# A change to a kernel

A Trainium2 kernel in raw Bass. Each change is traced through the code before it is run; then its result is given, and at the end why.

## The inputs

From the reference program:

~~~python
kernel_name = 'mk_prb_d1_jaxref_r8_6bd542'
~~~

The reference program's inputs, by name, type and shape:

~~~text
L0_attn_x: float32 [8, 512, 128]
L0_attn_delta: float32 [128, 2, 1]
L0_attn_alpha: float32 [128, 2, 1]
L0_attn_beta: float32 [128, 2, 1]
L0_attn_gamma: float32 [128, 2]
L0_attn_omega: float32 [128]
L0_ffn_Wg: float32 [4, 128, 4]
L0_ffn_bg: float32 [4, 4]
L0_ffn_W1: float32 [4, 128, 512]
L0_ffn_b1: float32 [4, 512]
L0_ffn_W2: float32 [4, 512, 128]
L0_ffn_b2: float32 [4, 128]
~~~

## The kernel

This version passes the check below. Parts that the changes do not touch are left out, as marked.

~~~python
from contextlib import ExitStack
from collections import namedtuple
import concourse.bass as bass
from concourse import mybir
F32 = mybir.dt.float32
F32R = mybir.dt.float32r
BF16 = mybir.dt.bfloat16
I32 = mybir.dt.int32
ALU = mybir.AluOpType
ACT = mybir.ActivationFunctionType
AX_X = mybir.AxisListType.X
P = 128
E = 4
R = 4
FC = 4
BLK = 512
HALF = 256
TILES = 4
GROUPS = 2
NB = 4
NT = NB * TILES
GT = NB * BLK
CLASSES = 6
EXTRAS = 5
LAG = 3
ZR = 4
YR = 2
WR = 3
GR = 4
TR = 4
RW = 133
ID_COL = 128
GATE_COL = 129
LN_EPS = 1e-05
RSQRT_MAGIC = 0x5F3759DF
NEWTON = 3
RSQRT_STEPS = 3 + 3 * NEWTON
EMA_STEPS = 7
CH = 256
ZERO_GATE = NB * E * BLK
PHASES = [(0, 0), (1, 0), (0, 1), (1, 1), (0, 2), (1, 2), (0, 3), (1, 3)]
PAIRS = [(0, 1), (0, 2), (0, 3), (1, 3), (2, 3), (1, 2)]
SORTED_JOBS = [("F", 0), ("F", 1), ("X", 0), ("X", 1), ("F", 2), ("X", 2), ("F", 3), ("X", 3), ("F", 4),
               ("X", 4), ("F", 5), ("F", 6), ("F", 7)]
Job = namedtuple("Job", "p g kind i b e n")
def job_list():
    jobs, first = [], []
    for p, (g, r) in enumerate(PHASES):
        first.append(len(jobs))
        if p == 0:
            jobs += [Job(p, g, "D", i, i // E, i % E, BLK) for i in range(NB * E)]
        else:
            jobs += [Job(p, g, kind, i, i // 2 if kind == "F" else None, None, BLK if kind == "F" else HALF)
                     for kind, i in SORTED_JOBS]
    return jobs, first
JOBS, FIRST = job_list()
DENSE = FIRST[1]
NJ = len(JOBS)
STEPS = FC * NJ
FINAL_PHASES = (6, 7)
def hi_on_dve(s):
    job, c = JOBS[s // FC], s % FC
    return c % 2 == 1 if job.kind == "X" else job.kind == "D" and c == 3 and s // FC % 2 == 1
def at(p, j, c):
    return FIRST[p] + j, c
def places():
    t = {("N", 0): (-1, 0), ("N", 1): (1, 1), ("N", 2): (1, 3), ("N", 3): (2, 1),
         ("N", 4): (4, 3), ("N", 5): (5, 1), ("N", 6): (5, 3), ("N", 7): (6, 1),
         ("P", 0, 0): (10, 1), ("P", 0, 1): (11, 1), ("P", 0, 2): (13, 1), ("P", 0, 3): at(1, 1, 0)}
    for b in range(NB):
        t["G", 0, b] = [(0, 1), (4, 1), (5, 2), (6, 0)][b]
    for b in range(NB):
        t["I", 1, b] = [(14, 0), (14, 1), (14, 3), (15, 1)][b]
    for p in range(1, 8):
        t["G", p, 0] = (15, 2) if p == 1 else at(p - 1, 11, 1)
        t["P", p, 0] = at(p, 11, 2)
        t["P", p, 1] = at(p, 11, 3)
        t["P", p, 2] = at(p, 12, 2)
        t["P", p, 3] = at(p + 1, 1, 0) if p < 7 else (NJ, 0)
        if p >= 2:
            for b in range(NB):
                t["I", p, b] = at(p - 1, *[(9, 2), (10, 0), (10, 2), (11, 0)][b])
    for c in range(16):
        p, k = 1 + c // 3, c % 3
        t["A", c] = at(p, *[(7, 1), (10, 1), (12, 0)][k])
    return dict(sorted(t.items(), key=lambda kv: kv[1]))
T_AT = places()
T_TURN = {name: n for n, name in enumerate(T_AT)}
def later(place, steps):
    s = place[0] * FC + place[1] + steps
    return s // FC, s % FC
S_AT = {}
for _name, _at in T_AT.items():
    if _name[0] in "NI" and _name != ("N", 0):
        S_AT[_name] = later(_at, 1)
    elif _name[0] == "P" and _name[1] not in FINAL_PHASES:
        S_AT[_name] = later(_at, 0)
S_AT = dict(sorted(S_AT.items(), key=lambda kv: kv[1]))
S_TURN = {("N", 0): 0} | {name: n + 1 for n, name in enumerate(S_AT)}
L_AT = {name: later(place, 4 if name[0] == "N" else 3) for name, place in S_AT.items() if name[0] in "NP"}
L_AT = dict(sorted(L_AT.items(), key=lambda kv: kv[1]))
L_TURN = {("N", 0): 0} | {name: n + 1 for n, name in enumerate(L_AT)}
Gate = namedtuple("Gate", "key g r b0 nb start")
GATES = [Gate(("N", 0), 0, 0, 0, 1, None), Gate(("N", 1), 0, 0, 1, 1, (2, 3)), Gate(("N", 2), 0, 0, 2, 2, (4, 0)),
         Gate(("N", 4), 1, 0, 0, 2, (7, 0)), Gate(("N", 6), 1, 0, 2, 2, (8, 0))]
for _p in range(6):
    _g, _r = PHASES[_p]
    GATES.append(Gate(("P", _p, 0), _g, _r + 1, 0, 2, (14, 2) if _p == 0 else at(_p, 12, 3)))
    GATES.append(Gate(("P", _p, 2), _g, _r + 1, 2, 2, at(_p + 1, 2, 1)))
G_TURN = {gate.key: n for n, gate in enumerate(GATES)}
def gate_of(name):
    for n, gate in enumerate(GATES):
        if gate.key[:-1] == name[:-1] and gate.key[-1] <= name[-1] < gate.key[-1] + gate.nb:
            return n
    raise KeyError(name)
RANK_AT = {p: (9, 2) if p == 1 else at(p - 1, 4, 0) for p in range(1, 8)}
LAST_GATE = {p: G_TURN["N", 6] if p == 1 else G_TURN["P", p - 2, 2] for p in range(1, 8)}
G_EVENTS = [name for name in T_AT if name[0] == "G"]
MISC = [((-1, 0), 1, "logits", ("N", 0)), ((-1, 1), 0, "gates", 0)]
# ... lines 120 to 123 left out
MISC = [(kind, key) for _, _, kind, key in sorted(MISC, key=lambda entry: entry[:2])]
def misc_before(kind, key, other):
    return sum(k == other for k, _ in MISC[:MISC.index((kind, key))])
EMA_AT = [[(4, 0), (4, 1), (4, 2), (4, 3), (6, 0), (6, 2)], [(6, 3), (8, 0), (8, 1), (8, 2), (8, 3), (10, 0)],
          [(10, 1), (10, 2), (10, 3), (11, 0), (11, 1), (11, 3)]]
EMA_TANH_AT = [(6, 1), (9, 0), (11, 2)]
TABLE_AT = [(7, 0), (7, 2), (8, 0), (9, 0)]
TABLE_STEPS = 19
GATE_STEPS = 10
CLASS_STEPS = 3
SCATTERS_A_STEP = 2
CT = {"hhi": (0, 8), "hlo": (8, 16), "mid": (16, 20), "number": (20, 25), "row": (25, 33), "pair": (33, 45),
      "holds": (45, 69), "extra": (69, 165), "one": (165, 197)}
def ema_and_routed_ffn_kernel(nc, x, delta, alpha, beta, gamma, omega, Wg, bg, W1, b1, W2, b2, out):
    B, T, H = x.shape
    F = W1.shape[2]
    N = delta.shape[1]
    EMA_SCALE = (1.0 / N) ** 0.5
    ROWS = E * FC + E + 1
    assert (B, T, H, F, N) == (GROUPS * NB, BLK, P, FC * P, 2)
    x_v = x.rearrange("b (t p) h -> p b t h", p=P)
    out_v = out.rearrange("b (t p) h -> b p t h", p=P)
    out_rows = out.rearrange("b t h -> (b t) h")
    with ExitStack() as ctx:
        def sb(name, shape, dt=F32):
            return ctx.enter_context(nc.sbuf_tensor(name, shape, dt))
        def ps(name, shape):
            return ctx.enter_context(nc.psum_tensor(name, shape, F32))
        def sem(name):
            return ctx.enter_context(nc.semaphore(name))
        x_tok = sb("x_tok", [P, B * TILES, H])
        xn_T = sb("xn_T", [P, B * T])
# ... lines 156 to 159 left out
        sorted_rows = [nc.dram_tensor(f"sorted_rows{g}", [GT, RW], F32, kind="Internal").ap() for g in range(GROUPS)]
        gate_rows = [nc.dram_tensor(f"gate_rows{g}", [ZERO_GATE + HALF], F32, kind="Internal").ap()
# ... lines 162 to 229 left out
        ema_q = sb("ema_q", [P, N])
        ema_c = sb("ema_c", [P, 3, N])
        omega_half = sb("omega_half", [P, 1])
        q_tab = sb("q_tab", [P, N, 1 + CH])
        zeros = sb("zeros", [P, 1 + CH])
        ema = sb("ema", [P, N, 1 + CH])
        pre = sb("pre", [P, CH])
        pre_tanh = sb("pre_tanh", [P, CH])
        attn = sb("attn", [P, 2, CH])
        warm = sb("warm", [P, 1])
        z = ps("z", [P, ZR, BLK])
# ... lines 241 to 246 left out
        total_ps = misc[:, 352:352 + CLASSES]
        omega_col = cols[:, E * FC + E:ROWS]
        x_in = [sem(f"x_in{n}") for n in range(4)]
        w1_in = [sem(f"w1_in{e}") for e in range(E)]
# ... lines 251 to 277 left out
        ema_exp = sem("ema_exp")
        ema_chain = sem("ema_chain")
        q_ready = sem("q_ready")
        state_copied = sem("state_copied")
# ... lines 282 to 288 left out
        added = sem("added")
        spare_full = sem("spare_full")
        spare_free = sem("spare_free")
        cur_hi_ready = sem("cur_hi_ready")
        cur_ready = sem("cur_ready")
        logits_full = sem("logits_full")
        logits_taken = sem("logits_taken")
        gate_step = sem("gate_step")
        gap_done = sem("gap_done")
        gate_arg_done = sem("gate_arg_done")
        tanh_done = sem("tanh_done")
        gate_ready = sem("gate_ready")
        class_step = sem("class_step")
        member_ready = sem("member_ready")
        rank_full = sem("rank_full")
        rank_step = sem("rank_step")
        rank_taken = sem("rank_taken")
        position_ready = sem("position_ready")
        ident_ready = sem("ident_ready")
        table_step = sem("table_step")
        table_ready = sem("table_ready")
        ema_step = sem("ema_step")
        pre_tanh_done = sem("pre_tanh_done")
        def wait(eng, s, value):
            if value > 0:
                eng.wait_ge(s, value)
        def block_cols(b):
            return slice(b * BLK, (b + 1) * BLK)
        def tiles_of(b, nb=1):
            return slice(b * TILES, (b + nb) * TILES)
        def w1(job, c):
            w = w_all[:, job.e] if job.kind == "D" else w_job[:, slot(job)]
            return w[:, c * P:(c + 1) * P], w[:, F + c * P:F + (c + 1) * P]
        def w2(job, c):
            w = w_all[:, job.e] if job.kind == "D" else w_job[:, slot(job)]
            return w[:, 2 * F + c * P:2 * F + (c + 1) * P], w[:, 3 * F + c * P:3 * F + (c + 1) * P]
        def slot(job):
            return (FIRST[job.p] + turn_in_phase(job) - DENSE) % WR
        def turn_in_phase(job):
            return SORTED_JOBS.index((job.kind, job.i))
        def uses(j):
            return (j - DENSE) // WR + 1
        def hi_count(s, on_dve):
            return sum(hi_on_dve(n) == on_dve for n in range(s + 1))
        def block_done(p, b):
            return E * (b + 1) if p == 0 else FIRST[p] + (10, 10, 11, 13)[b]
        def where(name):
            if name[0] == "N":
                return name[1] // NB, name[1] % NB
            return PHASES[name[1]][0], name[2]
        def gate_stores(n):
            return n + 1 + sum(NB - 1 for name in G_EVENTS[:n + 1] if name[1] > 0)
        def tables_before(n):
            return sum(LAST_GATE[p] < n for p in range(1, 8))
        block = ctx.enter_context(nc.Block())
        @block.sync
        def _(sp):
            def load_w2(e):
                sp.dma_start(w2_raw[:, e].rearrange("p (c h) -> p c h", h=H),
                             W2[e].rearrange("(c p) h -> p c h", p=P)).then_inc(w2_in[e], 16)
# ... lines 349 to 360 left out
            def from_table(p, k, top):
                sp.reg_load(number, table_i[p % 2][0:1, k:k + 1])
                return sp.snap(number, min_val=0, max_val=top)
            def job_weights(j):
                job = JOBS[j]
# ... lines 366 to 373 left out
                if j >= DENSE + WR:
                    sp.wait_ge(z_full, FC * (j - WR + 1))
                sp.dma_start(w_job[:, n, 0:2 * F].bitcast(F32),
                             w_all[:, bass.ds(e, 1), 0:2 * F].rearrange("p o f -> p (o f)").bitcast(F32)
# ... lines 378 to 387 left out
            def gates_out(name):
                n = G_EVENTS.index(name)
                b0, nb = (name[2], 1) if name[1] == 0 else (0, NB)
                sp.wait_ge(spare_free, T_TURN[name] + 1)
                for b in range(b0, b0 + nb):
                    k = (b - b0) * TILES
                    sp.dma_start(gate_rows[PHASES[name[1]][0]][b * E * BLK:(b + 1) * E * BLK]
                                 .rearrange("(e t p) -> t e p", e=E, p=P),
                                 gate_T[k:k + TILES, :].rearrange("t (e p) -> t e p", e=E)).then_inc(gate_rows_out, 16)
                sp.wait_ge(gate_rows_out, 16 * gate_stores(n))
            def broadcast_gate(j):
                job = JOBS[j]
                wait(sp, combined, j - GR + 1)
                if job.kind == "D":
                    start = (job.b * E + job.e) * BLK
                elif job.kind == "F":
                    start = from_table(job.p, 8 + job.i, ZERO_GATE - BLK)
                else:
                    start = from_table(job.p, 26 + job.i, ZERO_GATE)
                src = gate_rows[job.g][start:start + BLK] if job.kind == "D" else gate_rows[job.g][bass.ds(start, job.n)]
                sp.dma_start(gate_bc[:, j % GR, 0:job.n], src.partition_broadcast(P)).then_inc(gate_bc_in[j % GR], 16)
            def store_x(b):
                sp.wait_ge(spare_free, T_TURN["A", 2 * b + 1] + 1)
                sp.dma_start(out_v[b], x_tok[:, tiles_of(b), :]).then_inc(x_stored, 16)
            sp.wait_ge(consts, 5)
# ... lines 413 to 430 left out
        def _(pool):
# ... lines 432 to 445 left out
            def split_weights(e, second, hi_here):
                raw, raw_in = (w2_raw, w2_in) if second else (w1_raw, w1_in)
                hi = w_all[:, e, 2 * F * second:2 * F * second + F]
                lo = w_all[:, e, 2 * F * second + F:2 * F * (second + 1)]
                if hi_here:
                    pool.wait_ge(raw_in[e], 16)
                    pool.tensor_copy(hi, raw[:, e]).then_inc(w_hi, 1)
                pool.wait_ge(w_hi, 2 * e + second + 1)
                pool.tensor_tensor(lo, raw[:, e], hi.bitcast(F32), ALU.subtract).then_inc(w_lo, 1)
# ... lines 455 to 457 left out
            def row_parts():
                pool.wait_ge(w_lo, 2 * E)
                for g in range(GROUPS):
                    pool.iota(ident_i[g][:], pattern=[[P, NT]], base=g * GT, channel_multiplier=1
                              ).then_inc(row_consts, 1)
                    pool.memset(rows[g][:, :, GATE_COL:RW], 0.0).then_inc(row_consts, 1)
                    pool.wait_ge(row_consts, 3 * g + 2)
                    pool.tensor_copy(rows[g][:, :, ID_COL:ID_COL + 1].rearrange("p t o -> p (t o)"),
                                     ident_i[g][:]).then_inc(row_consts, 1)
# ... lines 467 to 479 left out
            def part(name):
                return ct[0:1, CT[name][0]:CT[name][1]]
            def count_up(out_ap, pattern, base):
                pool.iota(out_ap, pattern=pattern, base=base, channel_multiplier=0,
                          allow_small_or_imprecise_dtypes=True).then_inc(table_consts, 1)
# ... lines 485 to 503 left out
            def scan_multiplier():
                pool.wait_ge(consts, 5)
                pool.wait_ge(q_ready, 1)
                for n in range(N):
                    pool.tensor_scalar(q_tab[:, n, :], zeros[:], ema_q[:, n:n + 1], None, ALU.add).then_inc(consts, 1)
                pool.wait_ge(consts, 5 + N)
                pool.memset(q_tab[:, :, 0:1], 0.0).then_inc(q_ready, 1)
            def ln_apply(b):
                pool.wait_ge(rstd_step, RSQRT_STEPS * (2 if b < 4 else 3))
                for t in range(TILES):
                    n = b * TILES + t
                    ins = pool.tensor_scalar(rows[b // NB][:, n % NT, 0:H], x_tok[:, n, :], mv[:, n, 0:1],
                                             rstd[:, n:n + 1], ALU.subtract, ALU.mult)
                ins.then_inc(xn_ready, 1)
            def state_copy(b):
                pool.wait_ge(spare_free, T_TURN["N", b] + 1)
                pool.tensor_copy(state[0][:, block_cols(b)], xn_T[:, block_cols(b)]).then_inc(state_copied, 1)
            def split_lo(name):
                g, b = where(name)
                src = xn_T[:, name[1] * BLK:(name[1] + 1) * BLK] if name[0] == "N" else state[g][:, block_cols(b)]
                pool.wait_ge(cur_hi_ready, S_TURN[name] + 1)
                pool.tensor_tensor(cur_lo[g][:, block_cols(b)], src, cur_hi[g][:, block_cols(b)].bitcast(F32),
                                   ALU.subtract).then_inc(cur_ready, 1)
            half_at = pool.alloc_register("half_at")
            def add(j):
                job = JOBS[j]
                if job.kind == "X":
                    if job.i == 0:
                        pool.wait_ge(table_ready, job.p)
                    pool.reg_load(half_at, table_i[job.p % 2][0:1, 21 + job.i:22 + job.i])
                    cols_at = bass.ds(pool.snap(half_at, min_val=0, max_val=GT - HALF), HALF)
                else:
                    cols_at = block_cols(job.b)
                pool.wait_ge(combined, j + 1)
                wait(pool, added, j)
                if job.kind == "D":
                    pool.wait_ge(state_copied, job.b + 1)
                pool.tensor_tensor(state[job.g][:, cols_at], state[job.g][:, cols_at], weighted[:, j % TR, 0:job.n],
                                   ALU.add).then_inc(added, 1)
            def scatter(p, t):
                g = PHASES[p][0]
                if t == 0:
                    pool.wait_ge(position_ready, p)
                    pool.wait_ge(gate_ready, LAST_GATE[p] + 1)
                    if p == 1:
                        pool.wait_ge(xn_ready, B)
                        pool.wait_ge(row_consts, 6)
                    else:
                        pool.wait_ge(spare_free, T_TURN["P", p - 2, NB - 1] + 1)
                pool.indirect_dma_start(sorted_rows[g], bass.IndirectOffsetOnAxis(ap=position_i[g][:, t:t + 1], axis=0),
                                        rows[g][:, t, :], None).then_inc(scattered, 16)
            def load_sorted(p):
                g = PHASES[p][0]
                pool.wait_ge(scattered, 16 * NT * p)
                for b in range(NB):
                    pool.dma_start(rows[g][:, tiles_of(b), :],
                                   sorted_rows[g][b * BLK:(b + 1) * BLK].rearrange("(t p) w -> p t w", p=P)
                                   ).then_inc(row_in[b], 16)
            def finish(p, b):
                g = PHASES[p][0]
                if b == 0:
                    pool.wait_ge(ident_ready, p - 5)
                    pool.wait_ge(x_stored, 16 * B)
                pool.wait_ge(spare_free, T_TURN["P", p, b] + 1)
                for t in range(b * TILES, (b + 1) * TILES):
                    pool.indirect_dma_start(out_rows, bass.IndirectOffsetOnAxis(ap=ident_i[g][:, t:t + 1], axis=0),
                                            rows[g][:, t, 0:H], None, compute_op=ALU.add).then_inc(out_done, 16)
            state_copy(0)
            for j in range(NJ):
                for c in range(FC):
                    if c == 2 and j > 0:
                        add(j - 1)
                    if (j, c) == (0, 0):
# ... lines 577 to 584 left out
                    if (j, c) == (4, 1):
                        sort_consts()
                    if (j, c) == (6, 3):
                        job_consts()
                    for name, when in S_AT.items():
                        if when == (j, c):
                            if name[0] == "N" and name[1] < NB:
                                state_copy(name[1])
                            split_lo(name)
                    for p in range(1, 8):
                        for t in range(NT):
                            if later(RANK_AT[p], 3 + t // SCATTERS_A_STEP) == (j, c):
                                scatter(p, t)
                        if (j, c) == ((12, 3) if p == 1 else at(p - 1, 7, 0)):
                            load_sorted(p)
                    for p in FINAL_PHASES:
                        for b in range(NB):
                            if later(T_AT["P", p, b], 2) == (j, c):
                                finish(p, b)
            add(NJ - 1)
            for b in range(NB):
                if later(T_AT["P", 7, b], 2) >= (NJ, 0):
                    finish(7, b)
            pool.wait_ge(out_done, 16 * B * TILES)
        @block.scalar
        def _(act):
            act.dma_start(w1_raw[:, 0], W1[0]).then_inc(w1_in[0], 16)
            for n, v in enumerate((delta, alpha)):
                act.dma_start(ema_in[:, n, :], v.rearrange("d n o -> d (n o)")).then_inc(ema_coef_in, 16)
            act.dma_start(side[0:E * FC, :], b1.rearrange("e (c p) -> (e c) p", p=P)).then_inc(side_in, 16)
            act.dma_start(side[E * FC:E * FC + E, :], b2).then_inc(side_in, 16)
            act.dma_start(side[E * FC + E:ROWS, :], omega.rearrange("(o p) -> o p", o=1)).then_inc(side_in, 16)
            def split_weights_hi(e):
                act.wait_ge(w1_in[e], 16)
                nc.scalar.copy(w_all[:, e, 0:F], w1_raw[:, e]).then_inc(w_hi, 1)
                act.wait_ge(w2_in[e], 16)
                nc.scalar.copy(w_all[:, e, 2 * F:3 * F], w2_raw[:, e]).then_inc(w_hi, 1)
            def from_spare(name):
                act.wait_ge(spare_full, T_TURN[name] + 1)
                if name == ("N", 0):
                    act.wait_ge(cur_ready, 1)
                g, b = where(name)
                if name[0] == "N":
                    dst = xn_T[:, name[1] * BLK:(name[1] + 1) * BLK]
                    src = spare[:]
                elif name[0] == "I":
                    dst, src = state[g][:, block_cols(b)], spare[:]
                elif name[0] == "G":
                    n = G_EVENTS.index(name)
                    wait(act, gate_rows_out, 16 * gate_stores(n - 1))
                    nt = TILES if name[1] == 0 else NT
                    dst, src = gate_T[0:nt, :], spare[0:nt, :]
# ... lines 637 to 640 left out
            split_weights_hi(0)
            act.wait_ge(ema_coef_in, 16 * 2)
            nc.scalar.activation(ema_e[:], ema_in[:, 0:2, :], ACT.Exp, scale=-1.0).then_inc(ema_exp, 1)
            act.wait_ge(consts, 2)
            nc.scalar.activation(warm[:], ident[:, 0:1], ACT.Gelu_apprx_tanh)
            act.wait_ge(side_psum, 1)
            nc.scalar.copy(cols[:], misc[:, 0:ROWS]).then_inc(cols_ready, 1)
            split_weights_hi(1)
            from_spare(("N", 0))
            act.wait_ge(cols_ready, 1)
            nc.scalar.copy(b_all[:, :, 0:FC], cols[:, 0:E * FC].rearrange("p (e c) -> p e c", c=FC)).then_inc(b_ready, 1)
            nc.scalar.copy(b_all[:, :, FC:FC + 1].rearrange("p e o -> p (e o)"),
                           cols[:, E * FC:E * FC + E]).then_inc(b_ready, 1)
            act.wait_ge(b_ready, 2)
            def gate_tanh_of(n):
                gate = GATES[n]
                act.wait_ge(gate_arg_done, n + 1)
                nc.scalar.activation(gate_tanh[:, tiles_of(gate.b0, gate.nb), :],
                                     gate_arg[:, tiles_of(gate.b0, gate.nb), :], ACT.Tanh).then_inc(tanh_done, 1)
            def attention_tanh(c):
                act.wait_ge(ema_step, EMA_STEPS * (c + 1))
                nc.scalar.activation(pre_tanh[:], pre[:], ACT.Tanh).then_inc(pre_tanh_done, 1)
            for j, job in enumerate(JOBS):
                for c in range(FC):
                    s = FC * j + c
                    zs = z[:, s % ZR, 0:job.n]
                    if c == 0 and job.kind != "D":
                        act.wait_ge(job_b_in[slot(job)], 16 * uses(j))
                    bias = b_all[:, job.e, c:c + 1] if job.kind == "D" else b_job[:, slot(job), c:c + 1]
                    act.wait_ge(z_full, s + 1)
                    nc.scalar.activation(zs, zs, ACT.Gelu_apprx_tanh, bias=bias).then_inc(gelu_done, 1)
                    if not hi_on_dve(s):
                        act.wait_ge(gelu_done, s + 1)
                        nc.scalar.copy(h_hi[:, s % ZR, 0:job.n], zs).then_inc(hi_act, 1)
                    if s == 0:
                        gate_tanh_of(0)
                    for name, when in T_AT.items():
                        if name[0] != "A" and name != ("N", 0) and when == (j, c):
                            from_spare(name)
                    for n, gate in enumerate(GATES):
                        if n > 0 and later(gate.start, 4) == (j, c):
                            gate_tanh_of(n)
                    for chunk in range(16):
                        if at(1 + chunk // 3, *EMA_TANH_AT[chunk % 3]) == (j, c):
                            attention_tanh(chunk)
            from_spare(("P", 7, NB - 1))
        @block.vector
        def _(dve):
            def ln_stats(b):
                n0 = b * TILES
                for t in range(n0, n0 + TILES):
                    ins = dve.bn_stats(bn[:, t, :], x_tok[:, t, :])
                ins.then_inc(stats, 1)
                dve.wait_ge(stats, 2 * b + 1)
                for t in range(n0, n0 + TILES):
                    ins = dve.bn_aggr(mv[:, t, :], bn[:, t, :])
                ins.then_inc(stats, 1)
            def ln_rsqrt(k, b0, nb):
                here = tiles_of(b0, nb)
                n0 = RSQRT_STEPS * k
                dve.wait_ge(stats, 2 * (b0 + nb))
                dve.tensor_scalar(var_eps[:, here], mv[:, here, 1], LN_EPS, None, ALU.add).then_inc(rstd_step, 1)
                dve.wait_ge(rstd_step, n0 + 1)
                dve.tensor_scalar(half_bits[:, here], var_eps[:, here].bitcast(I32), 1, None,
                                  ALU.logical_shift_right).then_inc(rstd_step, 1)
                dve.wait_ge(rstd_step, n0 + 2)
# ... lines 707 to 730 left out
            dve.tensor_tensor(wg_split[:, :, 1, :], wg_raw[:], wg_split[:, :, 0, :].bitcast(F32),
                              ALU.subtract).then_inc(wg_ready, 1)
            dve.wait_ge(spare_full, 1)
            dve.tensor_copy(cur_hi[0][:, 0:BLK], spare[:]).then_inc(cur_hi_ready, 1)
            dve.wait_ge(cur_hi_ready, 1)
# ... lines 736 to 740 left out
            def ema_coefficients():
                dve.wait_ge(ema_exp, 1)
                dve.wait_ge(ema_out_in, 32)
                dve.tensor_scalar(ema_s[:], ema_e[:], 1.0, None, ALU.add).then_inc(ema_chain, 1)
                dve.wait_ge(ema_chain, 1)
                dve.reciprocal(ema_e[:], ema_s[:]).then_inc(ema_chain, 1)
                dve.wait_ge(ema_chain, 2)
                dve.tensor_tensor(ema_pa[:], ema_e[:, 0, :], ema_e[:, 1, :], ALU.mult).then_inc(ema_chain, 1)
                dve.wait_ge(ema_chain, 3)
                dve.tensor_scalar(ema_q[:], ema_pa[:], -1.0, 1.0, ALU.mult, ALU.add).then_inc(q_ready, 1)
                dve.tensor_tensor(ema_c[:, 0, :], ema_e[:, 0, :], ema_in[:, 2, :], ALU.mult).then_inc(ema_chain, 1)
                dve.tensor_scalar(ema_c[:, 1, :], ema_in[:, 3, :], EMA_SCALE, 0.5, ALU.mult,
                                  ALU.mult).then_inc(ema_chain, 1)
                dve.wait_ge(ema_chain, 5)
                dve.tensor_tensor(ema_c[:, 2, :], ema_c[:, 0, :], ema_c[:, 1, :], ALU.mult).then_inc(ema_chain, 1)
                dve.wait_ge(cols_ready, 1)
                dve.tensor_scalar(omega_half[:], omega_col, 0.5, None, ALU.mult).then_inc(ema_chain, 1)
            def gates(n, part):
                key, g, r, b0, nb, _ = GATES[n]
# ... lines 760 to 766 left out
                if part == 0:
                    dve.wait_ge(logits_full, misc_before("gates", n, "logits"))
                    wait(dve, rank_full, misc_before("gates", n, "ranks"))
                    bias = bg_bc[:, r:r + 1, :].broadcast_to([P, nt, E])
                    dve.tensor_tensor(lg[:, here, :], logit_ps[g][:, here, 0, :], bias, ALU.add).then_inc(gate_step, 1)
# ... lines 772 to 774 left out
                if part == 1:
                    dve.wait_ge(logits_taken, n + 1)
                    wait(dve, table_ready, tables_before(n))
                    dve.tensor_reduce(top1[:, here], lg[:, here, :], AX_X, ALU.max).then_inc(gate_step, 1)
                    dve.tensor_tensor(beats, other, mine, ALU.is_gt).then_inc(gate_step, 1)
# ... lines 780 to 804 left out
            def gate_weights(n):
                key, g, r, b0, nb, _ = GATES[n]
                here = tiles_of(b0, nb)
                if n in (0, 3):
                    dve.wait_ge(row_consts, 3 * g + 3)
                dve.wait_ge(tanh_done, n + 1)
                dve.scalar_tensor_tensor(out=rows[g][:, here, GATE_COL:GATE_COL + E], in0=gate_tanh[:, here, :],
                                         scalar=1.0, in1=half_sel[:, here, :], op0=ALU.add,
                                         op1=ALU.mult).then_inc(gate_ready, 1)
            def classes(n):
                here = tiles_of(GATES[n].b0, GATES[n].nb)
                nt = GATES[n].nb * TILES
                def chosen(e0, e1):
                    return half_sel[:, here, e0:e1].rearrange("p t e -> p e t")
                dve.scalar_tensor_tensor(out=member[:, 0:3, here], in0=chosen(0, 1).broadcast_to([P, 3, nt]), scalar=4.0,
                                         in1=chosen(1, 4), op0=ALU.mult, op1=ALU.mult).then_inc(class_step, 1)
                dve.scalar_tensor_tensor(out=member[:, 3:5, here], in0=chosen(3, 4).broadcast_to([P, 2, nt]), scalar=4.0,
                                         in1=chosen(1, 3), op0=ALU.mult, op1=ALU.mult).then_inc(class_step, 1)
                dve.scalar_tensor_tensor(out=member[:, 5:6, here], in0=chosen(1, 2), scalar=4.0,
                                         in1=chosen(2, 3), op0=ALU.mult, op1=ALU.mult).then_inc(class_step, 1)
            def count_members(p):
                if p == 1:
                    dve.wait_ge(table_consts, 7)
                dve.wait_ge(class_step, CLASS_STEPS * 2 * p)
                dve.tensor_tensor_scan(so_far[:].rearrange("p c t -> p (c t)"), restart[:].rearrange("p c t -> p (c t)"),
                                       member[:].rearrange("p c t -> p (c t)"), 0.0, ALU.mult,
                                       ALU.add).then_inc(member_ready, 1)
# ... lines 832 to 851 left out
            def const(name):
                return ct[0:1, CT[name][0]:CT[name][1]]
            def table(p, part):
# ... lines 855 to 908 left out
                if part == 3:
# ... lines 910 to 917 left out
                    dve.tensor_copy(table_i[p % 2][:, 0:26], table_f[:, 0:26])
                    dve.tensor_scalar(table_i[p % 2][:, 26:31], table_f[:, 26:31], float(ZERO_GATE), None,
                                      ALU.add).then_inc(table_ready, 1)
            def idents(p):
                g = PHASES[p][0]
                for b in range(NB):
                    dve.wait_ge(row_in[b], 16 * p)
                dve.tensor_copy(ident_i[g][:], rows[g][:, :, ID_COL:ID_COL + 1].rearrange("p t o -> p (t o)")
                                ).then_inc(ident_ready, 1)
            def split_hi(name):
                g, b = where(name)
                src = xn_T[:, name[1] * BLK:(name[1] + 1) * BLK] if name[0] == "N" else state[g][:, block_cols(b)]
                if name[0] == "P":
                    dve.wait_ge(added, block_done(name[1], b))
                else:
                    dve.wait_ge(spare_free, T_TURN[name] + 1)
                dve.tensor_copy(cur_hi[g][:, block_cols(b)], src).then_inc(cur_hi_ready, 1)
            def combine(j):
                job = JOBS[j]
                b2_col = b_all[:, job.e, FC:FC + 1] if job.kind == "D" else b_job[:, slot(job), FC:FC + 1]
                if j == 0:
                    dve.wait_ge(b_ready, 2)
                if job.kind != "D":
                    dve.wait_ge(job_b_in[slot(job)], 16 * uses(j))
                dve.wait_ge(y_full, j + 1)
                dve.wait_ge(gate_bc_in[j % GR], 16 * (j // GR + 1))
                wait(dve, added, j + 1 - TR)
                dve.scalar_tensor_tensor(out=weighted[:, j % TR, 0:job.n], in0=y[:, j % YR, 0:job.n], scalar=b2_col,
                                         in1=gate_bc[:, j % GR, 0:job.n], op0=ALU.add,
                                         op1=ALU.mult).then_inc(combined, 1)
            dve.memset(ema[:, :, 0:1], 0.0).then_inc(ema_step, 1)
            def attention(c, part):
                s0 = EMA_STEPS * c + 1
                chunk = slice(c * CH, (c + 1) * CH)
                half = slice(c % 2, c % 2 + CH)
                if part in (0, 1):
                    dve.wait_ge(q_ready, 2)
                    dve.wait_ge(ema_step, s0)
                    dve.tensor_tensor_scan(ema[:, part, 1:1 + CH], q_tab[:, part, half], xn_T[:, chunk],
                                           ema[:, part, 0:1], ALU.mult, ALU.add).then_inc(ema_step, 1)
                if part == 2:
                    dve.tensor_scalar(pre[:], xn_T[:, chunk], omega_half[:], None, ALU.mult).then_inc(ema_step, 1)
                    dve.wait_ge(ema_step, s0 + 2)
                    dve.tensor_copy(ema[:, :, 0:1], ema[:, :, CH:CH + 1]).then_inc(ema_step, 1)
                if part in (3, 4):
                    n = part - 3
                    dve.wait_ge(ema_step, s0 + 4 + n)
                    dve.scalar_tensor_tensor(out=pre[:], in0=ema[:, n, 1:1 + CH], scalar=ema_c[:, 2, n:n + 1],
                                             in1=pre[:], op0=ALU.mult, op1=ALU.add).then_inc(ema_step, 1)
                if part == 5:
                    dve.wait_ge(pre_tanh_done, c + 1)
                    if c >= 2:
                        dve.wait_ge(spare_full, T_TURN["A", c - 2] + 1)
                    dve.scalar_tensor_tensor(out=attn[:, c % 2, :], in0=pre_tanh[:], scalar=1.0, in1=pre[:],
                                             op0=ALU.add, op1=ALU.mult).then_inc(ema_step, 1)
            def add_attention(c):
                dve.wait_ge(spare_full, T_TURN["A", c] + 1)
                x_here = x_tok[:, 2 * c:2 * c + 2, :].rearrange("p t h -> p (t h)")
                dve.tensor_tensor(x_here, spare[:, 0:CH], x_here, ALU.add).then_inc(spare_free, 1)
            for part in range(4):
                gates(0, part)
            for j, job in enumerate(JOBS):
                for c in range(FC):
                    s = FC * j + c
                    zs = z[:, s % ZR, 0:job.n]
                    hs = h_hi[:, s % ZR, 0:job.n]
                    if hi_on_dve(s):
                        dve.wait_ge(gelu_done, s + 1)
                        dve.tensor_copy(hs, zs).then_inc(hi_dve, 1)
                        dve.wait_ge(hi_dve, hi_count(s, True))
                    else:
                        dve.wait_ge(hi_act, hi_count(s, False))
                    dve.tensor_tensor(h_lo[:, s % ZR, 0:job.n], zs, hs.bitcast(F32), ALU.subtract).then_inc(lo_done, 1)
                    if c == 1 and j > 0:
                        combine(j - 1)
                    if (j, c) == (0, 0):
# ... lines 994 to 1012 left out
                    for n, gate in enumerate(GATES):
                        for part in range(4):
                            if n > 0 and later(gate.start, part) == (j, c):
                                gates(n, part)
                        if n > 0 and later(gate.start, 5) == (j, c):
                            gate_weights(n)
                            if n >= 3:
                                classes(n)
                    for p in range(1, 8):
                        if later(RANK_AT[p], -1) == (j, c):
                            count_members(p)
                        for part in range(2):
                            if later(RANK_AT[p], 1 + part) == (j, c):
                                positions(p, part)
                        for part in range(4):
                            if ((10 + part, 3) if p == 1 else at(p - 1, *TABLE_AT[part])) == (j, c):
                                table(p, part)
                    for p in FINAL_PHASES:
                        if at(p, 5, 0) == (j, c):
                            idents(p)
                    for chunk in range(16):
                        for part in range(6):
                            if at(1 + chunk // 3, *EMA_AT[chunk % 3][part]) == (j, c):
                                attention(chunk, part)
                        if T_AT["A", chunk] == (j, c):
                            add_attention(chunk)
            combine(NJ - 1)
        @block.tensor
        def _(pe):
            pe.wait_ge(consts, 2)
            def warm_up(count):
                for _ in range(count):
                    pe.transpose(z[:, ZR - 1, 0:P], ident[:], ident[:])
            def to_spare(name):
                turn = T_TURN[name]
                wait(pe, spare_free, turn)
                if name == ("N", 1):
                    pe.wait_ge(cur_ready, 1)
                if name[0] == "N":
# ... lines 1052 to 1059 left out
                    g, b = where(name)
                    pe.wait_ge(row_in[b], 16 * name[1])
                    src = [rows[g][:, b * TILES + t, 0:H] for t in range(TILES)]
                elif name[0] == "G":
                    g, b = where(name)
                    if name[1] == 0:
                        pe.wait_ge(gate_ready, (1, 2, 3, 3)[b])
                        here = tiles_of(b)
                    else:
                        for k in range(NB):
                            pe.wait_ge(row_in[k], 16 * name[1])
                        here = tiles_of(0, NB)
                    src = [rows[g][:, here, GATE_COL + e:GATE_COL + e + 1].rearrange("p t o -> p (t o)") for e in range(E)]
                else:
                    chunk = name[1]
                    pe.wait_ge(ema_step, EMA_STEPS * (chunk + 1) + 1)
                    src = [attn[:, chunk % 2, t * P:(t + 1) * P] for t in range(CH // P)]
                for t, part in enumerate(src):
                    ins = pe.transpose(spare[0:part.shape[1], t * P:(t + 1) * P], part, ident[:])
                ins.then_inc(spare_full, 1)
            def logits(name):
                g, b = where(name)
                n = gate_of(name)
                wait(pe, logits_taken, misc_before("logits", name, "gates"))
                wait(pe, rank_taken, misc_before("logits", name, "places"))
                if n == 0:
                    pe.wait_ge(wg_ready, 2)
                    pe.wait_ge(cols_ready, 1)
                pe.wait_ge(cur_ready, S_TURN[name] + 1)
                w = wg_split[:, GATES[n].r, :, :].rearrange("p s e -> p (s e)")
                for t in range(TILES):
                    here = slice(b * BLK + t * P, b * BLK + (t + 1) * P)
                    dst = logit_ps[g][:, b * TILES + t].rearrange("p s e -> p (s e)")
                    pe.matmul(dst, cur_hi[g][:, here], w, start=True, stop=False)
                    ins = pe.matmul(dst, cur_lo[g][:, here], w, start=False, stop=True)
                ins.then_inc(logits_full, 1)
            def ranks(p):
                pe.wait_ge(member_ready, p)
                wait(pe, rank_taken, p - 1)
                pe.wait_ge(logits_taken, misc_before("ranks", p, "gates"))
                pe.matmul(rank_ps, before_m[:], member[:].rearrange("p c t -> p (c t)"), start=True, stop=False)
                pe.matmul(rank_ps, ones_m[:], so_far[:].rearrange("p c t -> p (c t)"), start=False, stop=True)
                pe.matmul(total_ps, ones_m[:], so_far[:, :, NT - 1:NT].rearrange("p c o -> p (c o)"), start=True,
                          stop=True).then_inc(rank_full, 1)
            half_at = [pe.alloc_register(f"half_at{i}") for i in range(EXTRAS)]
            extra_cols = {}
            def load_extras(p):
                pe.wait_ge(table_ready, p)
                for i in range(EXTRAS):
                    pe.reg_load(half_at[i], table_i[p % 2][0:1, 21 + i:22 + i])
                    extra_cols[i] = pe.snap(half_at[i], min_val=0, max_val=GT - HALF)
            def up(s):
                j, c = divmod(s, FC)
                job = JOBS[j]
                if c == 0:
                    if job.kind == "D" and job.e == 0:
                        pe.wait_ge(cur_ready, S_TURN["N", job.b] + 1)
                    if job.kind == "F":
                        pe.wait_ge(cur_ready, S_TURN["I", job.p, job.b] + 1)
                    if job.kind == "X":
                        pe.wait_ge(cur_ready, S_TURN["I", job.p, NB - 1] + 1)
                    if job.kind == "D" and job.b == 0:
                        pe.wait_ge(w_lo, 2 * job.e + 1)
                    if job.kind != "D":
# ... lines 1124 to 1130 left out
            def down(s):
                j, c = divmod(s, FC)
                job = JOBS[j]
                if c == 0:
                    if job.kind == "D" and job.b == 0:
                        pe.wait_ge(w_lo, 2 * job.e + 2)
                    if job.kind != "D":
                        pe.wait_ge(job_w2_in[slot(job)], 16 * uses(j))
                    wait(pe, combined, j + 1 - YR)
                pe.wait_ge(lo_done, s + 1)
                hi, lo = w2(job, c)
                dst = y[:, j % YR, 0:job.n]
                pe.matmul(dst, hi, h_hi[:, s % ZR, 0:job.n], start=(c == 0), stop=False)
                pe.matmul(dst, hi, h_lo[:, s % ZR, 0:job.n], start=False, stop=False)
                ins = pe.matmul(dst, lo, h_hi[:, s % ZR, 0:job.n], start=False, stop=(c == FC - 1))
                if c == FC - 1:
                    ins.then_inc(y_full, 1)
            warm_up(40)
# ... lines 1149 to 1174 left out
_INS = ['L0_attn_x', 'L0_attn_delta', 'L0_attn_alpha', 'L0_attn_beta', 'L0_attn_gamma', 'L0_attn_omega',
        'L0_ffn_Wg', 'L0_ffn_bg', 'L0_ffn_W1', 'L0_ffn_b1', 'L0_ffn_W2', 'L0_ffn_b2']
_OUTS = [((8, 512, 128), 'float32')]
def kernel(**inputs):
# ... lines 1179 to 1184 left out
    for name in _INS:
        a = _np.ascontiguousarray(inputs[name])
        arrays[f"in_{name}_dram"] = a
        args.append(nc.dram_tensor(f"in_{name}_dram", a.shape, _mybir.dt.from_np(a.dtype), kind="ExternalInput").ap())
    for i, (shape, dtype) in enumerate(_OUTS):
        dt = _mybir.dt.from_np(_np.dtype(dtype))
        args.append(nc.dram_tensor(f"out_{i}_dram", shape, dt, kind="ExternalOutput").ap())
# ... lines 1192 to 1196 left out
~~~

## The check

Each version is built for the chip and then run in the instruction-level simulator with its race detector on. The run must end, and the outputs must be finite and agree with the reference within bounds. A version can fail by a data race, a semaphore race, a deadlock, NaN or inf, wrong values, a read of memory that it has not written, or a refusal by the build. The simulator fills memory that was never written with NaN and refuses most reads of bytes that still belong to an earlier tile. The race detector takes semaphore waits and drains, with what follows from them, as order. Queue order serves between TensorE's matmuls and transposes, except in the row-tile case below; on another engine it does not order a compute instruction's write after an earlier compute instruction's read, whatever the distance. It also counts as data races, when nothing orders them, two engines on one PSUM bank and 32-partition quadrant, reads included; two matmuls from different row tiles of one tiling mode into one bank and quadrant; and two Pool instructions in which different Q7 cores both read or both write the same 16 partitions, the cores being counted from each operand's start partition. A wait on an engine's compute instruction covers its earlier compute instructions. Most reads of SBUF or PSUM bytes last written under another tensor's name are refused, padding included.

## Change 1, to the kernel above

~~~diff
--- before.py
+++ after.py
@@ -35,7 +35,8 @@
 RSQRT_MAGIC = 0x5F3759DF
 NEWTON = 3
 RSQRT_STEPS = 3 + 3 * NEWTON
-EMA_STEPS = 7
+SCAN_STEPS = 3
+MIX_STEPS = 4
 CH = 256
 ZERO_GATE = NB * E * BLK
 PHASES = [(0, 0), (1, 0), (0, 1), (1, 1), (0, 2), (1, 2), (0, 3), (1, 3)]
@@ -60,7 +61,7 @@
 FINAL_PHASES = (6, 7)
 def hi_on_dve(s):
     job, c = JOBS[s // FC], s % FC
-    return c % 2 == 1 if job.kind == "X" else job.kind == "D" and c == 3 and s // FC % 2 == 1
+    return job.kind == "D" and c == 3 and s // FC % 2 == 1
 def at(p, j, c):
     return FIRST[p] + j, c
 def places():
@@ -307,7 +308,8 @@
         ident_ready = sem("ident_ready")
         table_step = sem("table_step")
         table_ready = sem("table_ready")
-        ema_step = sem("ema_step")
+        ema_scanned = sem("ema_scanned")
+        ema_mixed = sem("ema_mixed")
         pre_tanh_done = sem("pre_tanh_done")
         def wait(eng, s, value):
             if value > 0:
@@ -540,6 +542,24 @@
                     pool.wait_ge(state_copied, job.b + 1)
                 pool.tensor_tensor(state[job.g][:, cols_at], state[job.g][:, cols_at], weighted[:, j % TR, 0:job.n],
                                    ALU.add).then_inc(added, 1)
+            def attention_mix(c, part):
+                s0 = MIX_STEPS * c
+                chunk = slice(c * CH, (c + 1) * CH)
+                if part == 2:
+                    pool.wait_ge(ema_chain, 7)
+                    pool.tensor_scalar(pre[:], xn_T[:, chunk], omega_half[:], None, ALU.mult).then_inc(ema_mixed, 1)
+                if part in (3, 4):
+                    n = part - 3
+                    pool.wait_ge(ema_scanned, SCAN_STEPS * c + 3)
+                    pool.wait_ge(ema_mixed, s0 + 1 + n)
+                    pool.scalar_tensor_tensor(out=pre[:], in0=ema[:, n, 1:1 + CH], scalar=ema_c[:, 2, n:n + 1],
+                                              in1=pre[:], op0=ALU.mult, op1=ALU.add).then_inc(ema_mixed, 1)
+                if part == 5:
+                    pool.wait_ge(pre_tanh_done, c + 1)
+                    if c >= 2:
+                        pool.wait_ge(spare_full, T_TURN["A", c - 2] + 1)
+                    pool.scalar_tensor_tensor(out=attn[:, c % 2, :], in0=pre_tanh[:], scalar=1.0, in1=pre[:],
+                                              op0=ALU.add, op1=ALU.mult).then_inc(ema_mixed, 1)
             def scatter(p, t):
                 g = PHASES[p][0]
                 if t == 0:
@@ -597,6 +617,10 @@
                                 scatter(p, t)
                         if (j, c) == ((12, 3) if p == 1 else at(p - 1, 7, 0)):
                             load_sorted(p)
+                    for chunk in range(16):
+                        for stage in range(2, 6):
+                            if at(1 + chunk // 3, *EMA_AT[chunk % 3][stage]) == (j, c):
+                                attention_mix(chunk, stage)
                     for p in FINAL_PHASES:
                         for b in range(NB):
                             if later(T_AT["P", p, b], 2) == (j, c):
@@ -658,7 +682,7 @@
                 nc.scalar.activation(gate_tanh[:, tiles_of(gate.b0, gate.nb), :],
                                      gate_arg[:, tiles_of(gate.b0, gate.nb), :], ACT.Tanh).then_inc(tanh_done, 1)
             def attention_tanh(c):
-                act.wait_ge(ema_step, EMA_STEPS * (c + 1))
+                act.wait_ge(ema_mixed, MIX_STEPS * c + 3)
                 nc.scalar.activation(pre_tanh[:], pre[:], ACT.Tanh).then_inc(pre_tanh_done, 1)
             for j, job in enumerate(JOBS):
                 for c in range(FC):
@@ -945,31 +969,21 @@
                 dve.scalar_tensor_tensor(out=weighted[:, j % TR, 0:job.n], in0=y[:, j % YR, 0:job.n], scalar=b2_col,
                                          in1=gate_bc[:, j % GR, 0:job.n], op0=ALU.add,
                                          op1=ALU.mult).then_inc(combined, 1)
-            dve.memset(ema[:, :, 0:1], 0.0).then_inc(ema_step, 1)
-            def attention(c, part):
-                s0 = EMA_STEPS * c + 1
+            dve.memset(ema[:, :, 0:1], 0.0).then_inc(ema_scanned, 1)
+            def attention_scan(c, part):
+                s0 = SCAN_STEPS * c + 1
                 chunk = slice(c * CH, (c + 1) * CH)
                 half = slice(c % 2, c % 2 + CH)
                 if part in (0, 1):
                     dve.wait_ge(q_ready, 2)
-                    dve.wait_ge(ema_step, s0)
+                    dve.wait_ge(ema_scanned, s0)
+                    if c > 0:
+                        dve.wait_ge(ema_mixed, MIX_STEPS * c - 1)
                     dve.tensor_tensor_scan(ema[:, part, 1:1 + CH], q_tab[:, part, half], xn_T[:, chunk],
-                                           ema[:, part, 0:1], ALU.mult, ALU.add).then_inc(ema_step, 1)
+                                           ema[:, part, 0:1], ALU.mult, ALU.add).then_inc(ema_scanned, 1)
                 if part == 2:
-                    dve.tensor_scalar(pre[:], xn_T[:, chunk], omega_half[:], None, ALU.mult).then_inc(ema_step, 1)
-                    dve.wait_ge(ema_step, s0 + 2)
-                    dve.tensor_copy(ema[:, :, 0:1], ema[:, :, CH:CH + 1]).then_inc(ema_step, 1)
-                if part in (3, 4):
-                    n = part - 3
-                    dve.wait_ge(ema_step, s0 + 4 + n)
-                    dve.scalar_tensor_tensor(out=pre[:], in0=ema[:, n, 1:1 + CH], scalar=ema_c[:, 2, n:n + 1],
-                                             in1=pre[:], op0=ALU.mult, op1=ALU.add).then_inc(ema_step, 1)
-                if part == 5:
-                    dve.wait_ge(pre_tanh_done, c + 1)
-                    if c >= 2:
-                        dve.wait_ge(spare_full, T_TURN["A", c - 2] + 1)
-                    dve.scalar_tensor_tensor(out=attn[:, c % 2, :], in0=pre_tanh[:], scalar=1.0, in1=pre[:],
-                                             op0=ALU.add, op1=ALU.mult).then_inc(ema_step, 1)
+                    dve.wait_ge(ema_scanned, s0 + 2)
+                    dve.tensor_copy(ema[:, :, 0:1], ema[:, :, CH:CH + 1]).then_inc(ema_scanned, 1)
             def add_attention(c):
                 dve.wait_ge(spare_full, T_TURN["A", c] + 1)
                 x_here = x_tok[:, 2 * c:2 * c + 2, :].rearrange("p t h -> p (t h)")
@@ -1031,9 +1045,9 @@
                         if at(p, 5, 0) == (j, c):
                             idents(p)
                     for chunk in range(16):
-                        for part in range(6):
+                        for part in range(3):
                             if at(1 + chunk // 3, *EMA_AT[chunk % 3][part]) == (j, c):
-                                attention(chunk, part)
+                                attention_scan(chunk, part)
                         if T_AT["A", chunk] == (j, c):
                             add_attention(chunk)
             combine(NJ - 1)
@@ -1072,7 +1086,7 @@
                     src = [rows[g][:, here, GATE_COL + e:GATE_COL + e + 1].rearrange("p t o -> p (t o)") for e in range(E)]
                 else:
                     chunk = name[1]
-                    pe.wait_ge(ema_step, EMA_STEPS * (chunk + 1) + 1)
+                    pe.wait_ge(ema_mixed, MIX_STEPS * (chunk + 1))
                     src = [attn[:, chunk % 2, t * P:(t + 1) * P] for t in range(CH // P)]
                 for t, part in enumerate(src):
                     ins = pe.transpose(spare[0:part.shape[1], t * P:(t + 1) * P], part, ident[:])
~~~

### Trace

1. Hunks in order.
- Constants: `EMA_STEPS = 7` becomes `SCAN_STEPS = 3` and `MIX_STEPS = 4`.
- `hi_on_dve`: the odd-c steps of X jobs move their `h_hi` copy from DVE to ACT (`hi_act`, `hi_dve`, PSUM `z`).
- Semaphore `ema_step` is replaced by `ema_scanned` and `ema_mixed`.
- Pool gains `attention_mix`, parts 2 to 5: `pre`, `attn`, `ema`, `ema_c`, `omega_half`, `pre_tanh`, `xn_T`.
- Pool loop: stages 2 to 5 are called after `load_sorted` and before `finish`.
- ACT `attention_tanh` waits `ema_mixed` 4c+3.
- DVE `attention_scan` keeps the memset, both scans and the carry copy; its loop runs parts 0 to 2.
- PE `to_spare` for "A" waits `ema_mixed` 4(c+1).

2. The `h_hi` move. For an X job at odd c, ACT runs `act.wait_ge(gelu_done, s + 1)` and then the copy with `hi_act`. DVE takes the `else` branch and waits `hi_count(s, False)`. Both sides count with the same function, so the totals agree. Can ACT overwrite `h_hi` slot s%4 while down(s-4) reads it? ACT has already waited `z_full` s+1, exactly as on even steps. With `LAG = 3`, down(s-4) precedes up(s) on PE. The DVE read of z follows the ACT copy through `hi_act`, so one z bank is not touched by both at once.

3. Counts on `ema_scanned`. The memset gives 1. For c=0, s0=1: both scans wait 1 and raise it to 3; the copy waits 3 and gives 4. For c=1, s0=4 and the copy gives 7. For c=15, s0=46, the scans reach 48 and the copy 49. Pool parts 3 and 4 wait 3c+3, which is 3, 6 and 48: both scans have ended. Only DVE increments it.

4. Counts on `ema_mixed`. For chunk c, part 2 gives 4c+1, part 3 gives 4c+2, part 4 gives 4c+3 and part 5 gives 4c+4. ACT waits 4c+3 (3, 7, 63), the finished `pre`. PE waits 4c+4 (4, 8, 64), `attn` written. Only Pool increments it, so no alternative increment can satisfy a wait.

5. Does a scan overwrite `ema` while Pool reads it? `dve.wait_ge(ema_mixed, MIX_STEPS * c - 1)` gives 3 for c=1 and 59 for c=15, which is part 4 of the previous chunk. The carry copy writes column 0 only, and Pool reads 1:1+CH. The next scan waits 3(c+1)+1, after that copy. These accesses are ordered.

6. Pool reads after writes. Part 3 waits 4c+1 for `pre` from part 2, and part 4 waits 4c+2. Part 5 waits `pre_tanh_done` c+1, which follows ACT's wait on 4c+3. `ema_chain`: add, reciprocal, product, `ema_c` 0, 1, 2 and `omega_half` make seven printed increments, so the wait on 7 covers both `ema_c` and `omega_half`. `xn_T` is written by ACT in phase 0; Pool's `split_lo` for N waits `cur_hi_ready`, which DVE gives after `spare_free`. N,7 is at (6,1), long before chunk 0.

7. `pre_tanh` and `attn`. ACT writes `pre_tanh` for c+1 after `ema_mixed` 4c+7, which covers part 5 of c. Part 5 from c=2 on waits `spare_full` of A c-2 before reusing `attn[:, c % 2]`.

8. The removed block carried a wait. Old part 0 waited for all seven steps of the previous chunk, so the new write to `pre` followed the old part 5 read. Now part 2 waits only `ema_chain` 7. Can it write `pre` while the preceding part 5 reads it? Queue order on Pool does not order a write after an earlier read, so another chain must exist.
- Chunk 0 to 1: part 5 at (6,2), part 2 at (8,1). In between Pool runs add(6) at (7,2). Its `added` wait covers only add(5), issued before part 5 in step (6,2), so that does not help. Its `combined` wait needs combine(6), which waits `y_full` of job 6. That is down(27). PE's transpose for A0 is placed at (7,1), step 29, and waits `ema_mixed` 4. The path would be part 5, PE wait, `y_full`, `combined`, add(6), part 2, if PE runs down(27) after that wait.
- Chunk 1 to 2: part 5 at (10,0), A1 at (10,1), add(9) at (10,2), part 2 at (10,3). The same path would serve here, under the same condition.
- Chunk 2 to the next phase: (11,3) to (4,2). Several adds lie between, whose `added` waits cover part 5.
The PE driver lines are left out; their order and the `T_AT` places are what the path rests on. ACT's read of `pre` is covered by part 5's own `pre_tanh_done` wait.

9. Deadlock. ACT at (6,1) waits for Pool (6,0), whose preceding add(4) needs down(19). ACT at (9,0) waits for Pool (8,3), preceded by add(7), which needs down(31). ACT at (11,2) waits for Pool (11,1), where `split_lo` of I 3 needs DVE (11,1), whose combine(10) needs down(43). That needs gelu 43, and ACT has already issued gelu 46 before its tanh. PE at A2, step 48, waits for Pool (11,3), which needs DVE step 47 and up(47). DVE scans wait on Pool (6,0), (8,3) and (11,1) from (6,3), (10,1) and the next (4,0). No cycle appears. Chunk 15 is the first chunk of phase 6; its A15 precedes `store_x` and the finish at (12,0).

10. Legality. Every `attention_mix` operand is in SBUF, starts at partition 0 and is fp32, so the no-PSUM rule for GpSimd on the Trainium skill's "GPSIMD Engine Reference" is kept. Q7 cores serve the same partitions throughout, so no cross-core clash arises. The Trainium skill does not say whether `scalar_tensor_tensor` is accepted on Pool; nothing printed forbids it. The arithmetic is the same in form and order.

11. Weighing. No certain fault was found. The riskiest access is Pool's part 2 write of `pre` after part 5 of the preceding chunk. It would be closed indirectly by `pe.wait_ge(ema_mixed, MIX_STEPS * (chunk + 1))` if that wait is followed by `y_full`, `combined` and `pool.wait_ge(combined, j + 1)`. The forecast is a pass, the residual risk being a data race there if the unseen PE order differs.

Verdict before the run: it passes the check (chance of passing: 77 in 100).

### Result

The version was refused by the build.

~~~text
ValueError: I-3595: Engine Pool is invalid for TensorScalarPtr instruction. Must be DVE. A scalar_tensor_tensor runs only on the Vector engine (DVE), and the compiler refuses the program. Use nc.vector.scalar_tensor_tensor
  line 1206, in kernel: ema_and_routed_ffn_kernel(nc, *args)
  line 432, in ema_and_routed_ffn_kernel: @block.gpsimd
  line 623, in _: attention_mix(chunk, stage)
  line 555, in attention_mix: pool.scalar_tensor_tensor(out=pre[:], in0=ema[:, n, 1:1 + CH], scalar=ema_c[:, 2, n:n + 1],
~~~

## Trying a fix

The build refuses `pool.scalar_tensor_tensor`: that instruction runs only on DVE. Line 555, cut after its `in1` tensor's scalar operand, is part 3 or 4 of `attention_mix`; part 5 makes the same slip. The change set it off by moving all three there from DVE.

To keep the mixing on Pool, each becomes `tensor_scalar` then `tensor_tensor`, both already used on Pool, with a semaphore wait between them. Scaling `ema` in place must follow the carry copy's read of column CH, so parts 3 and 4 wait for 3c+4. `pre_tanh` is also free to hold its sum in place, so no new tensor is needed.

A chunk then counts 1+2+2+2 = 7: `pre` is finished at 7c+5 and `attn` at 7c+7. The next scan waits 7c-2. Part 2 also gets a direct wait for 7c, since step 8's path rests on left-out PE lines.

~~~diff
--- before.py
+++ after.py
@@ -37,5 +37,5 @@
 RSQRT_STEPS = 3 + 3 * NEWTON
 SCAN_STEPS = 3
-MIX_STEPS = 4
+MIX_STEPS = 7
 CH = 256
 ZERO_GATE = NB * E * BLK
@@ -548,17 +548,20 @@
                 if part == 2:
                     pool.wait_ge(ema_chain, 7)
+                    wait(pool, ema_mixed, s0)
                     pool.tensor_scalar(pre[:], xn_T[:, chunk], omega_half[:], None, ALU.mult).then_inc(ema_mixed, 1)
                 if part in (3, 4):
                     n = part - 3
-                    pool.wait_ge(ema_scanned, SCAN_STEPS * c + 3)
-                    pool.wait_ge(ema_mixed, s0 + 1 + n)
-                    pool.scalar_tensor_tensor(out=pre[:], in0=ema[:, n, 1:1 + CH], scalar=ema_c[:, 2, n:n + 1],
-                                              in1=pre[:], op0=ALU.mult, op1=ALU.add).then_inc(ema_mixed, 1)
+                    pool.wait_ge(ema_scanned, SCAN_STEPS * c + 4)
+                    pool.tensor_scalar(ema[:, n, 1:1 + CH], ema[:, n, 1:1 + CH], ema_c[:, 2, n:n + 1], None,
+                                       ALU.mult).then_inc(ema_mixed, 1)
+                    pool.wait_ge(ema_mixed, s0 + 2 + 2 * n)
+                    pool.tensor_tensor(pre[:], ema[:, n, 1:1 + CH], pre[:], ALU.add).then_inc(ema_mixed, 1)
                 if part == 5:
                     pool.wait_ge(pre_tanh_done, c + 1)
                     if c >= 2:
                         pool.wait_ge(spare_full, T_TURN["A", c - 2] + 1)
-                    pool.scalar_tensor_tensor(out=attn[:, c % 2, :], in0=pre_tanh[:], scalar=1.0, in1=pre[:],
-                                              op0=ALU.add, op1=ALU.mult).then_inc(ema_mixed, 1)
+                    pool.tensor_scalar(pre_tanh[:], pre_tanh[:], 1.0, None, ALU.add).then_inc(ema_mixed, 1)
+                    pool.wait_ge(ema_mixed, s0 + 6)
+                    pool.tensor_tensor(attn[:, c % 2, :], pre_tanh[:], pre[:], ALU.mult).then_inc(ema_mixed, 1)
             def scatter(p, t):
                 g = PHASES[p][0]
@@ -683,5 +686,5 @@
                                      gate_arg[:, tiles_of(gate.b0, gate.nb), :], ACT.Tanh).then_inc(tanh_done, 1)
             def attention_tanh(c):
-                act.wait_ge(ema_mixed, MIX_STEPS * c + 3)
+                act.wait_ge(ema_mixed, MIX_STEPS * c + 5)
                 nc.scalar.activation(pre_tanh[:], pre[:], ACT.Tanh).then_inc(pre_tanh_done, 1)
             for j, job in enumerate(JOBS):
@@ -979,5 +982,5 @@
                     dve.wait_ge(ema_scanned, s0)
                     if c > 0:
-                        dve.wait_ge(ema_mixed, MIX_STEPS * c - 1)
+                        dve.wait_ge(ema_mixed, MIX_STEPS * c - 2)
                     dve.tensor_tensor_scan(ema[:, part, 1:1 + CH], q_tab[:, part, half], xn_T[:, chunk],
                                            ema[:, part, 0:1], ALU.mult, ALU.add).then_inc(ema_scanned, 1)
~~~

No `scalar_tensor_tensor` is left on Pool, and the split keeps the order of multiply and add. The new in-place writes are guarded: `ema` by the carry copy's count and the next scan's wait, `pre_tanh` by `pre_tanh_done` and ACT's wait for 7c+5. PE's `MIX_STEPS * (chunk + 1)` follows the new constant. The remaining risk is a fault that the build error hid, such as a deadlock through left-out lines; a pass is likely. Chance of passing: 86 in 100.

The patched version passed the check.

The pass confirms that the split calls build on Pool and that the seven-count waits agree; it was not run on a chip. The patch cures the fault for the check. It gives up the overlap of part 3 with the carry copy, and no run tested `wait(pool, ema_mixed, s0)` alone. The first sentence on line 555 misplaces an operand: `scalar=ema_c[:, 2, n:n + 1]` goes with `in0`, and `in1` stands on the next line.

## Why change 1 failed

An opcode is legal only on the engines that accept it, whatever the memory of its operands and whatever its semaphores; the build's own message supplies this rule for the fused call. Before the change these lines were protected by their engine: the printed kernel issued them as `dve.scalar_tensor_tensor`.

On a chip. The build refuses this version, so no program exists and nothing reaches a chip.

The trace in hindsight. Step 10 went wrong. It named the right question, whether `scalar_tensor_tensor` is accepted on Pool, and closed it with "nothing printed forbids it", the absence of a rule. In the printed kernel every `scalar_tensor_tensor` was issued on `dve`. Pool's printed compute calls were `tensor_copy`, `tensor_tensor`, `tensor_scalar`, `iota` and `memset`. That pattern did not prove a refusal, but it left the new opcode unsupported, and the risk deserved first place in step 11.

Step 8 also misnumbered. `EMA_AT` places go through `at(1 + chunk // 3, ...)`, and `FIRST[1]` is 16, so chunk 0's part 5 is at (22, 2) and the add before chunk 1's part 2 is add(22), not add(6). Step 9 repeats the relative places. The shift is uniform within a phase, so the relative order of these places is unchanged. The build refusal means that the indirect ordering of `pre` in step 8 was not run. The patched version orders that access directly, so its pass does not test the indirect path either.

To carry over. When a change moves instructions from DVE to Pool, check each opcode, besides operand memory and semaphores, against what the target engine accepts: a `scalar_tensor_tensor` on Pool is refused, while `tensor_scalar` and `tensor_tensor` passed there.
